# A change to a kernel

A Trainium2 kernel in raw Bass. Each change is traced through the code before it is run; then its result is given, and at the end why.

## The inputs

The reference program's inputs, by name, type and shape:

~~~text
x: float32 [32, 32, 128]
itok_B_0_63: int32 [32]
itok_B_0_2: int32 [32]
itok_B_0_7: int32 [32]
L0_cond_W: float32 [64, 128, 128]
L0_cond_b: float32 [64, 128]
L1_cond_W1: float32 [128, 32]
L1_cond_b1: float32 [32]
L1_cond_v: float32 [32]
L2_cond_weight: float32 [8, 128, 128]
L2_cond_bias: float32 [8, 128]
L3_cond_wi: float32 [512, 128]
L3_cond_wo: float32 [128, 512]
L3_cond_common_wi_a: float32 [16, 128]
L3_cond_common_wi_b: float32 [512, 16]
L3_cond_common_wo_a: float32 [16, 512]
L3_cond_common_wo_b: float32 [128, 16]
L3_cond_experts_wi_a: float32 [8, 16, 128]
L3_cond_experts_wi_b: float32 [8, 512, 16]
L3_cond_experts_wo_a: float32 [8, 16, 512]
L3_cond_experts_wo_b: float32 [8, 128, 16]
~~~

## The kernel

This version passes the check below. Parts that the changes do not touch are left out, as marked.

~~~python
from contextlib import ExitStack
import concourse.bass as bass
from concourse import mybir
F32 = mybir.dt.float32
F32R = mybir.dt.float32r
I32 = mybir.dt.int32
ALU = mybir.AluOpType
ACT = mybir.ActivationFunctionType
AX_X = mybir.AxisListType.X
P = 128
ALPHA = 2.0
NEG_INF = -1e30
def build_program(nc, x, cat_ids, type_ids, expert_ids, W0, b0, W1, b1, v, W2, b2, wi, wo,
                  cwi_a, cwi_b, cwo_a, cwo_b, ewi_a, ewi_b, ewo_a, ewo_b, out):
    B, S, D = x.shape
    NCAT = W0.shape[0]
    A = W1.shape[1]
    E = W2.shape[0]
    F = wi.shape[0]
    R = cwi_a.shape[0]
    Q = P // S
    NT = B // Q
    NG = NT // 2
    GB = 2 * Q
    HT = NT // 2
    HB = B // 2
    HN = HT * P
    NC = F // P
    assert D == P and S == 32 and A == 32 and E * R == P and HN == 512 and NT == 8 and NC == 4
    KB = NCAT + E
    DYN = 4
    PG = 2
    with ExitStack() as ctx:
        def sb(name, shape, dt=F32):
            return ctx.enter_context(nc.sbuf_tensor(name, shape, dt))
        def sem(name):
            return ctx.enter_context(nc.semaphore(name))
        bank = [ctx.enter_context(nc.psum_tensor(f"bank{i}", [P, 512], F32)) for i in range(8)]
        TURN = [bank[0], bank[1], bank[0], bank[1]]
        MIX = [bank[2], bank[3], bank[2], bank[2]]
        LOW2, OUT = bank[3], bank[4]
        RING = [bank[5], bank[6], bank[7]]
        ident = sb("ident", [P, P])
        quad = sb("quad", [P, Q, S])
# ... lines 45 to 48 left out
        krow = sb("krow", [KB, 1])
        oh_ids = sb("oh_ids", [KB, B], I32)
        oh_idf = sb("oh_idf", [KB, B])
        onehot = sb("onehot", [KB, NT, Q, S])
        ty_ids = sb("ty_ids", [P, B], I32)
# ... lines 54 to 67 left out
        ex_ids = sb("ex_ids", [P, B], I32)
        ex_f = sb("ex_f", [P, B])
        ex_off = sb("ex_off", [P, B])
        ex_le = sb("ex_le", [P, B])
        ex_mask = sb("ex_mask", [P, B])
        bias_rows = sb("bias_rows", [KB, 2 * D])
        w0_sb = sb("w0_sb", [P, B, D])
        w1_sb = sb("w1_sb", [P, A])
        b1_sb = sb("b1_sb", [P, 1])
        v_sb = sb("v_sb", [P, 1])
        v_blocks = sb("v_blocks", [P, Q, S])
        w2_nat = sb("w2_nat", [P, E, D])
        w2_t = sb("w2_t", [P, E, D])
        w2_sel = sb("w2_sel", [P, B, D])
        wi_nat = sb("wi_nat", [P, NC, D])
        wo_nat = sb("wo_nat", [P, P, NC])
        cwi_a_sb = sb("cwi_a_sb", [R, D])
        cwi_b_nat = sb("cwi_b_nat", [P, NC, R])
        cwo_a_sb = sb("cwo_a_sb", [R, P, NC])
        cwo_b_nat = sb("cwo_b_nat", [P, R])
        ewi_a_nat = sb("ewi_a_nat", [P, D])
# ... lines 89 to 91 left out
        ewo_b_nat = sb("ewo_b_nat", [P, E, R])
# ... lines 93 to 96 left out
        x0 = sb("x0", [P, NT, D])
        x0b = sb("x0b", [P, NT, D])
        b2tok = sb("b2tok", [P, NT, D])
        x0_t = sb("x0_t", [P, NT, P])
        x1 = sb("x1", [P, NT, D + 2])
        x1_t = sb("x1_t", [P, NT, P])
# ... lines 103 to 114 left out
        x3 = sb("x3", [P, NT, D])
# ... lines 116 to 122 left out
        mlp_t = [sb(f"mlp_t{h}", [P, HN]) for h in range(2)]
        out_sb = sb("out_sb", [P, NT, D])
        x_in = [sem(f"x_in{h}") for h in range(2)]
        w0_in = [sem(f"w0_in{g}") for g in range(NG)]
        w0_in_pool = [sem(f"w0_in_pool{g}") for g in range(NG)]
        oh_in, ty_in, ex_in, w1_in, b1_in, v_in, w2_in, bias_in = (sem(n) for n in (
            "oh_in", "ty_in", "ex_in", "w1_in", "b1_in", "v_in", "w2_in", "bias_in"))
        wi_in, wo_in, cwi_in, cwo_in, ewi_a_in, ewi_b_in, ewo_a_in, ewo_b_in = (sem(n) for n in (
            "wi_in", "wo_in", "cwi_in", "cwo_in", "ewi_a_in", "ewi_b_in", "ewo_a_in", "ewo_b_in"))
        out_done = sem("out_done")
        ident_zeroed, ident_ready, quad_step, quad_ready, rows_ready, bias_zeroed, ones_ready, x2b_ready = (
            sem(n) for n in ("ident_zeroed", "ident_ready", "quad_step", "quad_ready", "rows_ready",
                             "bias_zeroed", "ones_ready", "x2b_ready"))
        ewi_b_ready = sem("ewi_b_ready")
        x0_turned, x1_turned, x2_turned, x3_turned = (sem(f"x{k}_turned") for k in range(4))
        w2_turned, cb_turned, prep_turned, bias_spread = (sem(n) for n in (
# ... lines 139 to 141 left out
        low_done, hid_done, low2_done, mlp_done, mlp_turned = (sem(n) for n in (
            "low_done", "hid_done", "low2_done", "mlp_done", "mlp_turned"))
        x0_t_ready, x1_t_ready, x2_t_ready, x3_hi_ready = (sem(n) for n in (
            "x0_t_ready", "x1_t_ready", "x2_t_ready", "x3_hi_ready"))
        w2_t_act, w2_sel_act, prep_hi, b2tok_ready, attn_ready, exp_ready = (sem(n) for n in (
            "w2_t_act", "w2_sel_act", "prep_hi", "b2tok_ready", "attn_ready", "exp_ready"))
        low_hi_ready, hid_hi_ready, low2_hi_ready, mlp_copied = (sem(n) for n in (
            "low_hi_ready", "hid_hi_ready", "low2_hi_ready", "mlp_copied"))
        idf_ready, onehot_ready, ex_step, ex_ready, dist_step, dist_ready, ty_step, mask_step = (
            sem(n) for n in ("idf_ready", "onehot_ready", "ex_step", "ex_ready", "dist_step",
                             "dist_ready", "ty_step", "mask_step"))
        mask_ready, cnt_step, cnt_ready, v_ready, cb_ready, prep_lo, x0b_ready = (sem(n) for n in (
            "mask_ready", "cnt_step", "cnt_ready", "v_ready", "cb_ready", "prep_lo", "x0b_ready"))
        w2_t_dve, w2_sel_dve, x1_ready, masked, top_ready, below_ready, below_t_ready = (sem(n) for n in (
            "w2_t_dve", "w2_sel_dve", "x1_ready", "masked", "top_ready", "below_ready", "below_t_ready"))
        probs_ready, den_ready, rden_ready, x2_ready, x3_ready, x3_lo_ready = (sem(n) for n in (
            "probs_ready", "den_ready", "rden_ready", "x2_ready", "x3_ready", "x3_lo_ready"))
        hid_used = sem("hid_used")
        low_m, low_lo_ready, hid_lo_ready, low2_m, low2_lo_ready, out_ready = (sem(n) for n in (
            "low_m", "low_lo_ready", "hid_lo_ready", "low2_m", "low2_lo_ready", "out_ready"))
        def tiles(g):
            return slice(2 * g, 2 * g + 2)
        def group_bank(b, w=P):
            return b[:, 0:2 * w].rearrange("p (t n) -> p t n", t=2)
        x_tok = x.rearrange("b s d -> (b s) d").rearrange("(t p) d -> p t d", p=P)
        out_tok = out.rearrange("b s d -> (b s) d").rearrange("(t p) d -> p t d", p=P)
        cat_row = cat_ids.rearrange("(o b) -> o b", o=1)
        type_row = type_ids.rearrange("(o b) -> o b", o=1)
        expert_row = expert_ids.rearrange("(o b) -> o b", o=1)
        def gather_w0(eng, regs, b_first, n, landed):
            eng.load(regs[:n], cat_row[0:1, b_first:b_first + n])
            for k in range(n):
                cat = eng.snap(regs[k], min_val=0, max_val=NCAT - 1)
                b = b_first + k
                eng.dma_start(w0_sb[:, b, :], W0[bass.ds(cat, 1), :, :].rearrange("o d h -> (o d) h"))\
                   .then_inc(landed[b // GB], 16)
        block = ctx.enter_context(nc.Block())
        @block.sync
        def _(sp):
            regs = [sp.alloc_register(f"sp_cat{k}") for k in range(DYN)]
            sp.dma_start(x0[:, 0:HT, :], x_tok[:, 0:HT, :]).then_inc(x_in[0], 16)
            for g in range(NG):
                gather_w0(sp, regs, GB * g, 4, w0_in)
                gather_w0(sp, regs, GB * g + 4, GB - 4 - PG, w0_in)
                if g == 1:
                    sp.dma_start(x0[:, HT:NT, :], x_tok[:, HT:NT, :]).then_inc(x_in[1], 16)
                    sp.dma_start(wi_nat[:, :, :], wi.rearrange("(p c) d -> p c d", c=NC)).then_inc(wi_in, 16)
                    sp.dma_start(wo_nat[:, :, :], wo.rearrange("d (p c) -> d p c", c=NC)).then_inc(wo_in, 16)
            for h in range(2):
                sp.wait_ge(out_ready, h + 1)
                t = slice(HT * h, HT * h + HT)
                sp.dma_start(out_tok[:, t, :], out_sb[:, t, :]).then_inc(out_done, 16)
            sp.wait_ge(out_done, 32)
        @block.gpsimd
        def _(pool):
            regs = [pool.alloc_register(f"pool_cat{k}") for k in range(PG)]
            pool.memset(ident[:, :], 0.0).then_inc(ident_zeroed, 1)
            pool.wait_ge(ident_zeroed, 1)
            pool.affine_select(out=ident[:, :], in_=ident[:, :], compare_op=ALU.not_equal, fill=1.0, base=0,
                               pattern=[[-1, P]], channel_multiplier=1).then_inc(ident_ready, 1)
            gather_w0(pool, regs, GB - PG, PG, w0_in_pool)
            pool.memset(bias_rows[:, :], 0.0).then_inc(bias_zeroed, 1)
            pool.iota(prow[:, :], [[0, 1]], 0, channel_multiplier=1,
                      allow_small_or_imprecise_dtypes=True).then_inc(rows_ready, 1)
            pool.iota(krow[0:NCAT, :], [[0, 1]], 0, channel_multiplier=1,
                      allow_small_or_imprecise_dtypes=True).then_inc(rows_ready, 1)
            pool.wait_ge(rows_ready, 2)
            pool.iota(krow[NCAT:KB, :], [[0, 1]], 0, channel_multiplier=1,
                      allow_small_or_imprecise_dtypes=True).then_inc(rows_ready, 1)
            pool.wait_ge(rows_ready, 3)
            pool.iota(dist_all[:, :, :], [[S, Q], [1, S]], 0, channel_multiplier=-1,
                      allow_small_or_imprecise_dtypes=True).then_inc(rows_ready, 1)
            pool.memset(quad[:, :, :], 1.0).then_inc(quad_step, 1)
            pool.wait_ge(quad_step, 1)
            pool.affine_select(out=quad[:, :, :], in_=quad[:, :, :], compare_op=ALU.is_ge, fill=0.0, base=0,
                               pattern=[[-S, Q], [0, S]], channel_multiplier=1).then_inc(quad_step, 1)
            pool.wait_ge(quad_step, 2)
            pool.affine_select(out=quad[:, :, :], in_=quad[:, :, :], compare_op=ALU.is_ge, fill=0.0, base=S - 1,
                               pattern=[[S, Q], [0, S]], channel_multiplier=-1).then_inc(quad_ready, 1)
            pool.memset(x1[:, :, D:D + 2], 1.0).then_inc(ones_ready, 1)
            gather_w0(pool, regs, 2 * GB - PG, PG, w0_in_pool)
            pool.dma_start(ewi_b_nat[:, :, :, :], ewi_b.rearrange("e (p c) r -> p e c r", c=NC)).then_inc(ewi_b_in, 16)
            pool.dma_start(ewo_a_nat[:, :, :], ewo_a.rearrange("e r (p c) -> (e r) p c", c=NC)).then_inc(ewo_a_in, 16)
            pool.dma_start(ewo_b_nat[:, :, :], ewo_b.rearrange("e d r -> d e r")).then_inc(ewo_b_in, 16)
            pool.dma_start(cwo_a_sb[:, :, :], cwo_a.rearrange("r (p c) -> r p c", c=NC)).then_inc(cwo_in, 16)
            pool.dma_start(cwo_b_nat[:, :], cwo_b).then_inc(cwo_in, 16)
            for g in range(2, NG):
                gather_w0(pool, regs, GB * g + GB - PG, PG, w0_in_pool)
            pool.wait_ge(ewi_b_in, 16)
            pool.tensor_copy(ewi_b_sb[:, :, :, :].rearrange("p c e r -> p e c r"), ewi_b_nat[:, :, :, :])\
                .then_inc(ewi_b_ready, 1)
            for g in range(NG):
                pool.wait_ge(b2tok_ready, g + 1)
                pool.wait_ge(x2_ready, 2 * (g + 1))
                pool.tensor_tensor(x2b[:, tiles(g), :], x2[:, tiles(g), :], b2tok[:, tiles(g), :],
                                   ALU.add).then_inc(x2b_ready, 1)
        @block.tensor
        def _(pe):
# ... lines 240 to 255 left out
            def turn_w2(n, b):
                for k in range(4):
                    mm = pe.transpose(b[:, k * P:k * P + P], w2_nat[:, 4 * n + k, :], ident[:, :])
                mm.then_inc(w2_turned, 1)
# ... lines 260 to 264 left out
                                       w[:, Q * t + q, :], start=True, stop=True)
                mm.then_inc(done, 1)
            def layer0(g):
                pe.wait_ge(w0_in[g], 16 * (GB - PG))
                pe.wait_ge(w0_in_pool[g], 16 * PG)
                pe.wait_ge(x0_t_ready, g + 1)
                rows_times(x0_t, w0_sb, g, l0_done)
            def turn_x1(g):
                pe.wait_ge(x1_ready, g + 1)
                turn_x(x1, g, TURN[g], x1_turned)
# ... lines 275 to 294 left out
            def turn_x2(g):
                pe.wait_ge(x2_ready, 2 * (g + 1))
                turn_x(x2, g, TURN[g], x2_turned)
            def layer2(g):
                pe.wait_ge(x2_t_ready, g + 1)
                pe.wait_ge(w2_sel_act, (g + 1) * GB // 2)
                pe.wait_ge(w2_sel_dve, (g + 1) * GB // 2)
                rows_times(x2_t, w2_sel, g, l2_done)
            def turn_x3(g):
                pe.wait_ge(x3_ready, g + 1)
                turn_x(x3, g, TURN[g], x3_turned)
# ... lines 306 to 321 left out
            def low_rank(h):
                wait_ring(h, 0)
                pe.wait_ge(x3_hi_ready, 2 * (h + 1))
                pe.wait_ge(x3_lo_ready, 2 * (h + 1))
                three(ring(h, 0), "small", 0, half(x3_hi, h), half(x3_lo, h), True, True).then_inc(low_done, 1)
            def hidden_dense(h, c):
                wait_ring(h, c + 1)
                three(ring(h, c + 1), "wi", c, half(x3_hi, h), half(x3_lo, h), True, False)
# ... lines 330 to 342 left out
                    mm.then_inc(low2_done, 1)
            def out_dense(h, c):
                if c == 0 and h == 1:
                    pe.wait_ge(out_ready, 1)
                mm = three(OUT[:, :], "wo", c, hid_hi[c][:, :], hid_lo[c][:, :], c == 0, False)
                mm.then_inc(hid_used, 1)
            def out_expert(h):
                pe.wait_ge(low2_hi_ready, h + 1)
                pe.wait_ge(low2_lo_ready, h + 1)
                three(OUT[:, :], "small", 1, low_hi[1][h][:, :], low_lo[1][h][:, :], False, True)\
                    .then_inc(mlp_done, 1)
            def turn_mlp(h):
                pe.wait_ge(mlp_copied, h + 1)
                for k in range(HT):
                    mm = pe.transpose(OUT[:, k * P:k * P + P], mlp_t[h][:, k * P:k * P + P], ident[:, :])
                mm.then_inc(mlp_turned, 1)
            pe.wait_ge(ident_ready, 1)
            turn_x0(0, bank[5], 0)
            turn_x0(1, bank[4], 0)
            pe.wait_ge(w2_in, 16)
            turn_w2(0, bank[6])
            turn_w2(1, bank[7])
            pe.wait_ge(onehot_ready, 2)
            pe.wait_ge(bias_in, 32)
            spread_bias(0, bank[0])
            spread_bias(1, bank[1])
            layer0(0)
            pe.wait_ge(cwi_in, 32)
            pe.wait_ge(ewi_a_in, 16)
            pe.wait_ge(x0b_ready, 2)
            pe.wait_ge(b2tok_ready, 2)
            turn_x1(0)
            attn_product(0)
            layer0(1)
            pe.wait_ge(x0_t_ready, 2)
            for c in range(NC):
                mm = pe.transpose(bank[4][0:R, c * P:c * P + P], cwi_b_nat[:, c, :], ident[:, :])
            mm.then_inc(cb_turned, 1)
            score_product(0)
            turn_x1(1)
            attn_product(1)
            pe.wait_ge(x_in[1], 16)
            turn_x0(2, bank[5], 0)
            turn_x0(3, bank[5], 256)
            score_product(1)
            pe.wait_ge(wi_in, 16)
            pe.wait_ge(cb_ready, 1)
            pe.wait_ge(w2_t_act, 1)
            for c in range(NC):
                pe.matmul(bank[6][:, c * P:c * P + P], wi_nat[:, c, :], ident[:, :], start=True, stop=False)
                mm = pe.matmul(bank[6][:, c * P:c * P + P], cwi_a_sb[:, :], cb_t[:, c, :], start=False, stop=True)
            mm.then_inc(prep_turned, 1)
            pool_rows(0)
            pe.wait_ge(ewi_b_ready, 1)
            pe.wait_ge(w2_t_dve, 1)
            for c in range(NC):
                mm = pe.transpose(bank[7][:, c * P:c * P + P], ewi_b_sb[:, c, :, :].rearrange("p e r -> p (e r)"), ident[:, :])
            mm.then_inc(prep_turned, 1)
# ... lines 401 to 425 left out
            low_rank(0)
            hidden_dense(0, 0)
            hidden_dense(0, 1)
            pe.wait_ge(x3_lo_ready, 2)
            pe.wait_ge(onehot_ready, 2)
            spread_bias(2, bank[0])
            spread_bias(3, bank[1])
            layer0(2)
            hidden_low(0, 0)
            hidden_low(0, 1)
            pe.wait_ge(x1_ready, 3)
            layer0(3)
            hidden_dense(0, 2)
            hidden_low(0, 2)
            pe.wait_ge(x0b_ready, 4)
            pe.wait_ge(b2tok_ready, 4)
            turn_x1(2)
            out_low(0, 0)
            out_dense(0, 0)
            turn_x1(3)
            attn_product(2)
            hidden_dense(0, 3)
            hidden_low(0, 3)
            pe.wait_ge(attn_ready, 3)
            attn_product(3)
            out_low(0, 1)
            pe.wait_ge(attn_ready, 4)
            score_product(2)
            out_dense(0, 1)
            pe.wait_ge(masked, 3)
            score_product(3)
            out_low(0, 2)
            out_low(0, 3)
            pe.wait_ge(masked, 4)
            pool_rows(2)
            out_dense(0, 2)
            pe.wait_ge(x2_ready, 6)
            pool_rows(3)
            turn_x2(2)
            out_dense(0, 3)
            pe.wait_ge(x2_ready, 8)
            layer2(2)
            turn_x2(3)
            out_expert(0)
            pe.wait_ge(x3_ready, 3)
            layer2(3)
            turn_x3(2)
            turn_x3(3)
            turn_mlp(0)
            low_rank(1)
            for c in range(2):
                hidden_dense(1, c)
            for c in range(2):
                hidden_low(1, c)
            hidden_dense(1, 2)
            hidden_low(1, 2)
            out_low(1, 0)
            out_dense(1, 0)
            hidden_dense(1, 3)
            hidden_low(1, 3)
            out_low(1, 1)
            out_low(1, 2)
            out_dense(1, 1)
            out_low(1, 3)
            out_dense(1, 2)
            out_dense(1, 3)
            out_expert(1)
            turn_mlp(1)
        @block.scalar
        def _(act):
            regs = [act.alloc_register(f"act_ex{k}") for k in range(DYN)]
            def copy_turned(dst, b, g, col, turned, ready):
                act.wait_ge(turned, g + 1)
                act.copy(dst[:, tiles(g), :].rearrange("p t n -> p (t n)"), b[:, col:col + 2 * P]).then_inc(ready, 1)
# ... lines 500 to 505 left out
            def keep_b2(g, b):
                act.wait_ge(x0b_ready, g + 1)
                act.copy(b2tok[:, tiles(g), :], b[:, :].rearrange("p (t n) -> p t n", t=2)[:, :, D:2 * D])\
                   .then_inc(b2tok_ready, 1)
            def attn_tanh(g):
                act.wait_ge(attn_in, g + 1)
                act.activation(attn[:, tiles(g), :].rearrange("p t l -> p (t l)"), MIX[g][:, 0:2 * S], ACT.Tanh,
                               bias=b1_sb[:, :]).then_inc(attn_ready, 1)
            def exp_scores(g):
                act.wait_ge(below_t_ready, g + 1)
                act.activation(probs_t[:, tiles(g), :].rearrange("p t l -> p (t l)"),
                               below_t[:, tiles(g), :].rearrange("p t l -> p (t l)"), ACT.Exp).then_inc(exp_ready, 1)
# ... lines 518 to 526 left out
            def hidden_high(h, c):
                act.wait_ge(hid_done, 4 * h + c + 1)
                if h == 1:
                    act.wait_ge(hid_used, c + 1)
                act.activation(hid_hi[c][:, :], RING[(5 * h + c + 1) % 3][:, :], ACT.Relu).then_inc(hid_hi_ready, 1)
            def copy_mlp(h):
                act.wait_ge(mlp_done, h + 1)
                act.copy(mlp_t[h][:, :], OUT[:, :]).then_inc(mlp_copied, 1)
            act.dma_start(oh_ids[0:NCAT, :], cat_row.partition_broadcast(NCAT)).then_inc(oh_in, 16)
            act.dma_start(oh_ids[NCAT:KB, :], expert_row.partition_broadcast(E)).then_inc(oh_in, 16)
            act.dma_start(w2_nat[:, :, :], W2.rearrange("e o h -> o e h")).then_inc(w2_in, 16)
            act.wait_ge(bias_zeroed, 1)
            act.dma_start(bias_rows[0:NCAT, 0:D], b0).then_inc(bias_in, 16)
            act.dma_start(bias_rows[NCAT:KB, D:2 * D], b2).then_inc(bias_in, 16)
            act.dma_start(w1_sb[:, :], W1).then_inc(w1_in, 16)
            for q in range(Q):
                act.dma_start(b1_sb[q * S:q * S + S, :], b1.rearrange("(a o) -> a o", o=1)).then_inc(b1_in, 16)
                act.dma_start(v_sb[q * S:q * S + S, :], v.rearrange("(a o) -> a o", o=1)).then_inc(v_in, 16)
            act.dma_start(ty_ids[:, :], type_row.partition_broadcast(P)).then_inc(ty_in, 16)
            act.dma_start(ex_ids[:, :], expert_row.partition_broadcast(P)).then_inc(ex_in, 16)
            act.dma_start(cwi_a_sb[:, :], cwi_a).then_inc(cwi_in, 16)
            act.dma_start(cwi_b_nat[:, :, :], cwi_b.rearrange("(p c) r -> p c r", c=NC)).then_inc(cwi_in, 16)
            act.dma_start(ewi_a_nat[:, :], ewi_a.rearrange("e r d -> (e r) d")).then_inc(ewi_a_in, 16)
            copy_turned(x0_t, bank[5], 0, 0, x0_turned, x0_t_ready)
            copy_turned(x0_t, bank[4], 1, 0, x0_turned, x0_t_ready)
            act.wait_ge(w2_turned, 1)
            act.copy(w2_t[:, 0:4, :].rearrange("p e n -> p (e n)"), bank[6][:, :]).then_inc(w2_t_act, 1)
            keep_b2(0, bank[0])
            keep_b2(1, bank[1])
            act.wait_ge(w2_t_act, 1)
            act.wait_ge(w2_t_dve, 1)
            select_w2(0)
            copy_turned(x1_t, TURN[0], 0, 0, x1_turned, x1_t_ready)
            act.wait_ge(b1_in, 64)
            attn_tanh(0)
            select_w2(1)
            copy_turned(x1_t, TURN[1], 1, 0, x1_turned, x1_t_ready)
            attn_tanh(1)
            act.wait_ge(x0_turned, 4)
            copy_turned(x0_t, bank[5], 2, 0, x0_turned, x0_t_ready)
            copy_turned(x0_t, bank[5], 3, 256, x0_turned, x0_t_ready)
            exp_scores(0)
            prep_high(0, "wi", bank[6], NC * P)
            exp_scores(1)
# ... lines 571 to 578 left out
            select_w2(2)
            select_w2(3)
            low_high(0, 0, low_m, low_hi_ready)
            keep_b2(2, bank[0])
            keep_b2(3, bank[1])
            hidden_high(0, 0)
            hidden_high(0, 1)
            copy_turned(x1_t, TURN[2], 2, 0, x1_turned, x1_t_ready)
            hidden_high(0, 2)
            copy_turned(x1_t, TURN[3], 3, 0, x1_turned, x1_t_ready)
            attn_tanh(2)
            hidden_high(0, 3)
            attn_tanh(3)
            exp_scores(2)
            exp_scores(3)
            copy_turned(x2_t, TURN[2], 2, 0, x2_turned, x2_t_ready)
# ... lines 595 to 605 left out
        def _(dve):
# ... lines 607 to 675 left out
            def low_low(k, h, hi_ready, ready):
                dve.wait_ge(hi_ready, h + 1)
                dve.tensor_tensor(low_lo[k][h][:, :], low[k][h][:, :], low_hi[k][h][:, :].bitcast(F32), ALU.subtract)\
                   .then_inc(ready, 1)
# ... lines 680 to 682 left out
                                         in1=hid_hi[c][:, :].bitcast(F32), op0=ALU.max, op1=ALU.subtract)\
                   .then_inc(hid_lo_ready, 1)
            def finish(h):
                t = slice(HT * h, HT * h + HT)
                dve.wait_ge(mlp_turned, h + 1)
                dve.tensor_tensor(out_sb[:, t, :], OUT[:, :].rearrange("p (t n) -> p t n", t=HT), x3[:, t, :],
                                  ALU.add).then_inc(out_ready, 1)
            dve.wait_ge(oh_in, 32)
            dve.tensor_copy(oh_idf[:, :], oh_ids[:, :]).then_inc(idf_ready, 1)
            dve.wait_ge(idf_ready, 1)
            dve.wait_ge(rows_ready, 4)
            for h in range(2):
                dve.tensor_scalar(onehot[:, HT * h:HT * h + HT, :, :].rearrange("p t q s -> p (t q) s"),
                                  oh_idf[:, HB * h:HB * h + HB].unsqueeze(2).to_broadcast([KB, HB, S]),
                                  krow[:, :], None, ALU.is_equal).then_inc(onehot_ready, 1)
            add_b0(0, bank[0])
            add_b0(1, bank[1])
            dve.wait_ge(w2_turned, 2)
            dve.tensor_copy(w2_t[:, 4:8, :].rearrange("p e n -> p (e n)"), bank[7][:, :]).then_inc(w2_t_dve, 1)
            dve.wait_ge(quad_ready, 1)
            dve.wait_ge(v_in, 64)
            dve.tensor_scalar(v_blocks[:, :, :], quad[:, :, :], v_sb[:, :], None, ALU.mult).then_inc(v_ready, 1)
            dve.tensor_tensor(dist_own[:, :, :], dist_all[:, :, :], quad[:, :, :], ALU.mult).then_inc(dist_step, 1)
            dve.wait_ge(dist_step, 1)
            dve.tensor_reduce(dist[:, :], dist_own[:, :, :].rearrange("p q l -> p l q"), AX_X, ALU.add)\
               .then_inc(dist_ready, 1)
            dve.wait_ge(ty_in, 16)
            dve.tensor_copy(ty_f[:, :, :].rearrange("p t q -> p (t q)"), ty_ids[:, :]).then_inc(ty_step, 1)
            dve.wait_ge(ty_step, 1)
# ... lines 712 to 730 left out
            for n, part in enumerate((hide_a, hide_b, hide_c)):
                dve.tensor_tensor(part[:, :, :], is_ty[:, n, :].unsqueeze(2).to_broadcast([P, NT, S]),
                                  hide[:, n, :].unsqueeze(1).to_broadcast([P, NT, S]), ALU.mult).then_inc(mask_step, 1)
            dve.wait_ge(mask_step, 5)
            dve.tensor_tensor(hide_ab[:, :, :], hide_a[:, :, :], hide_b[:, :, :], ALU.add).then_inc(mask_step, 1)
            dve.wait_ge(mask_step, 7)
            dve.tensor_tensor(mask[:, :, :], hide_ab[:, :, :], hide_c[:, :, :], ALU.add).then_inc(mask_ready, 1)
            make_x1(0)
            dve.wait_ge(cnt_step, 2)
            dve.tensor_scalar(cnt_b[:, :], is_ty[:, 0, :], seen[:, 0:1], None, ALU.mult).then_inc(cnt_step, 1)
            dve.wait_ge(cnt_step, 3)
            dve.scalar_tensor_tensor(out=cnt_a[:, :], in0=is_ty[:, 1, :], scalar=seen[:, 1:2], in1=cnt_b[:, :],
# ... lines 743 to 750 left out
            dve.wait_ge(ex_step, 2)
            dve.tensor_scalar(ex_le[:, :], ex_off[:, :], 0.0, ALPHA, ALU.is_le, ALU.mult).then_inc(ex_step, 1)
            dve.wait_ge(ex_step, 3)
            dve.scalar_tensor_tensor(out=ex_mask[:, :], in0=ex_off[:, :], scalar=float(1 - R), in1=ex_le[:, :],
                                     op0=ALU.is_ge, op1=ALU.mult).then_inc(ex_ready, 1)
            dve.wait_ge(w2_t_act, 1)
            dve.wait_ge(w2_t_dve, 1)
            select_w2(0)
            make_x1(1)
            dve.wait_ge(cb_turned, 1)
            dve.tensor_scalar(cb_t[:, 0:NC, :].rearrange("r c n -> r (c n)"), bank[4][0:R, :], ALPHA, None, ALU.mult)\
               .then_inc(cb_ready, 1)
# ... lines 763 to 784 left out
            mask_low(0, 0, RING[0], low_done, low_m)
            select_w2(2)
            low_low(0, 0, low_hi_ready, low_lo_ready)
            add_b0(2, bank[0])
            add_b0(3, bank[1])
            make_x1(2)
            hidden_lo(0, 0)
            make_x1(3)
            hidden_lo(0, 1)
            select_w2(3)
            hidden_lo(0, 2)
            hidden_lo(0, 3)
            below_top(2)
            below_top(3)
            block_probs(2)
            block_probs(3)
# ... lines 801 to 805 left out
            make_x3(3)
            x3_low(2)
            x3_low(3)
            finish(0)
            mask_low(0, 1, RING[2], low_done, low_m)
            low_low(0, 1, low_hi_ready, low_lo_ready)
            for c in range(NC):
                hidden_lo(1, c)
            mask_low(1, 1, LOW2, low2_done, low2_m)
            low_low(1, 1, low2_hi_ready, low2_lo_ready)
            finish(1)
_INS = ["x", "itok_B_0_63", "itok_B_0_2", "itok_B_0_7", "L0_cond_W", "L0_cond_b", "L1_cond_W1", "L1_cond_b1",
# ... lines 818 to 820 left out
def kernel(**inputs):
# ... lines 822 to 827 left out
    for name in _INS:
        a = _np.ascontiguousarray(inputs[name])
        arrays[f"in_{name}_dram"] = a
        args.append(nc.dram_tensor(f"in_{name}_dram", a.shape, _mybir.dt.from_np(a.dtype), kind="ExternalInput").ap())
    shape = tuple(_np.shape(inputs["x"]))
    args.append(nc.dram_tensor("out_0_dram", shape, _mybir.dt.from_np(_np.dtype("float32")), kind="ExternalOutput").ap())
# ... lines 834 to 837 left out
~~~

## The check

Each version is built for the chip and then run in the instruction-level simulator with its race detector on. The run must end, and the outputs must be finite and agree with the reference within bounds. A version can fail by a data race, a semaphore race, a deadlock, NaN or inf, wrong values, a read of memory that it has not written, or a refusal by the build. The simulator fills memory that was never written with NaN and refuses most reads of bytes that still belong to an earlier tile. The race detector takes semaphore waits and drains, with what follows from them, as order. Queue order serves between TensorE's matmuls and transposes, except in the row-tile case below; on another engine it does not order a compute instruction's write after an earlier compute instruction's read, whatever the distance. It also counts as data races, when nothing orders them, two engines on one PSUM bank and 32-partition quadrant, reads included; two matmuls from different row tiles of one tiling mode into one bank and quadrant; and two Pool instructions in which different Q7 cores both read or both write the same 16 partitions, the cores being counted from each operand's start partition. A wait on an engine's compute instruction covers its earlier compute instructions. Most reads of SBUF or PSUM bytes last written under another tensor's name are refused, padding included.

## Change 1, to the kernel above

~~~diff
--- before.py
+++ after.py
@@ -36,6 +36,7 @@
         def sem(name):
             return ctx.enter_context(nc.semaphore(name))
         bank = [ctx.enter_context(nc.psum_tensor(f"bank{i}", [P, 512], F32)) for i in range(8)]
+        BIAS = [bank[0], bank[1], bank[3], bank[4]]
         TURN = [bank[0], bank[1], bank[0], bank[1]]
         MIX = [bank[2], bank[3], bank[2], bank[2]]
         LOW2, OUT = bank[3], bank[4]
@@ -70,6 +71,7 @@
         ex_off = sb("ex_off", [P, B])
         ex_le = sb("ex_le", [P, B])
         ex_mask = sb("ex_mask", [P, B])
+        warm = sb("warm", [1, 1])
         bias_rows = sb("bias_rows", [KB, 2 * D])
         w0_sb = sb("w0_sb", [P, B, D])
         w1_sb = sb("w1_sb", [P, A])
@@ -130,9 +132,10 @@
         wi_in, wo_in, cwi_in, cwo_in, ewi_a_in, ewi_b_in, ewo_a_in, ewo_b_in = (sem(n) for n in (
             "wi_in", "wo_in", "cwi_in", "cwo_in", "ewi_a_in", "ewi_b_in", "ewo_a_in", "ewo_b_in"))
         out_done = sem("out_done")
-        ident_zeroed, ident_ready, quad_step, quad_ready, rows_ready, bias_zeroed, ones_ready, x2b_ready = (
+        ident_zeroed, ident_ready, quad_step, quad_ready, rows_ready, ones_ready, x2b_ready = (
             sem(n) for n in ("ident_zeroed", "ident_ready", "quad_step", "quad_ready", "rows_ready",
-                             "bias_zeroed", "ones_ready", "x2b_ready"))
+                             "ones_ready", "x2b_ready"))
+        bias_zeroed, warm_done = sem("bias_zeroed"), sem("warm_done")
         ewi_b_ready = sem("ewi_b_ready")
         x0_turned, x1_turned, x2_turned, x3_turned = (sem(f"x{k}_turned") for k in range(4))
         w2_turned, cb_turned, prep_turned, bias_spread = (sem(n) for n in (
@@ -168,8 +171,8 @@
         cat_row = cat_ids.rearrange("(o b) -> o b", o=1)
         type_row = type_ids.rearrange("(o b) -> o b", o=1)
         expert_row = expert_ids.rearrange("(o b) -> o b", o=1)
-        def gather_w0(eng, regs, b_first, n, landed):
-            eng.load(regs[:n], cat_row[0:1, b_first:b_first + n])
+        def gather_w0(eng, regs, ids, b_first, n, landed):
+            eng.load(regs[:n], ids[0:1, b_first:b_first + n])
             for k in range(n):
                 cat = eng.snap(regs[k], min_val=0, max_val=NCAT - 1)
                 b = b_first + k
@@ -178,20 +181,22 @@
         block = ctx.enter_context(nc.Block())
         @block.sync
         def _(sp):
-            regs = [sp.alloc_register(f"sp_cat{k}") for k in range(DYN)]
+            regs = [sp.alloc_register(f"sp_cat{k}") for k in range(GB)]
+            sp.dma_start(oh_ids[0:NCAT, :], cat_row.partition_broadcast(NCAT)).then_inc(oh_in, 16)
             sp.dma_start(x0[:, 0:HT, :], x_tok[:, 0:HT, :]).then_inc(x_in[0], 16)
-            for g in range(NG):
-                gather_w0(sp, regs, GB * g, 4, w0_in)
-                gather_w0(sp, regs, GB * g + 4, GB - 4 - PG, w0_in)
-                if g == 1:
-                    sp.dma_start(x0[:, HT:NT, :], x_tok[:, HT:NT, :]).then_inc(x_in[1], 16)
-                    sp.dma_start(wi_nat[:, :, :], wi.rearrange("(p c) d -> p c d", c=NC)).then_inc(wi_in, 16)
-                    sp.dma_start(wo_nat[:, :, :], wo.rearrange("d (p c) -> d p c", c=NC)).then_inc(wo_in, 16)
+            gather_w0(sp, regs, cat_row, 0, GB - PG, w0_in)
+            sp.wait_ge(oh_in, 32)
+            gather_w0(sp, regs, oh_ids, GB, GB - PG, w0_in)
+            sp.dma_start(wi_nat[:, :, :], wi.rearrange("(p c) d -> p c d", c=NC)).then_inc(wi_in, 16)
+            sp.dma_start(wo_nat[:, :, :], wo.rearrange("d (p c) -> d p c", c=NC)).then_inc(wo_in, 16)
+            for g in range(2, NG):
+                gather_w0(sp, regs, oh_ids, GB * g, GB, w0_in)
             for h in range(2):
-                sp.wait_ge(out_ready, h + 1)
-                t = slice(HT * h, HT * h + HT)
-                sp.dma_start(out_tok[:, t, :], out_sb[:, t, :]).then_inc(out_done, 16)
-            sp.wait_ge(out_done, 32)
+                for k in range(2):
+                    g = 2 * h + k
+                    sp.wait_ge(out_ready, g + 1)
+                    sp.dma_start(out_tok[:, tiles(g), :], out_sb[:, tiles(g), :]).then_inc(out_done, 16)
+            sp.wait_ge(out_done, 16 * NG)
         @block.gpsimd
         def _(pool):
             regs = [pool.alloc_register(f"pool_cat{k}") for k in range(PG)]
@@ -199,16 +204,16 @@
             pool.wait_ge(ident_zeroed, 1)
             pool.affine_select(out=ident[:, :], in_=ident[:, :], compare_op=ALU.not_equal, fill=1.0, base=0,
                                pattern=[[-1, P]], channel_multiplier=1).then_inc(ident_ready, 1)
-            gather_w0(pool, regs, GB - PG, PG, w0_in_pool)
-            pool.memset(bias_rows[:, :], 0.0).then_inc(bias_zeroed, 1)
+            pool.iota(krow[0:NCAT, :], [[0, 1]], 0, channel_multiplier=1,
+                      allow_small_or_imprecise_dtypes=True).then_inc(rows_ready, 1)
+            pool.wait_ge(rows_ready, 1)
+            pool.iota(krow[NCAT:KB, :], [[0, 1]], 0, channel_multiplier=1,
+                      allow_small_or_imprecise_dtypes=True).then_inc(rows_ready, 1)
+            gather_w0(pool, regs, cat_row, GB - PG, PG, w0_in_pool)
+            pool.dma_start(x0[:, HT:NT, :], x_tok[:, HT:NT, :]).then_inc(x_in[1], 16)
+            pool.wait_ge(rows_ready, 2)
             pool.iota(prow[:, :], [[0, 1]], 0, channel_multiplier=1,
                       allow_small_or_imprecise_dtypes=True).then_inc(rows_ready, 1)
-            pool.iota(krow[0:NCAT, :], [[0, 1]], 0, channel_multiplier=1,
-                      allow_small_or_imprecise_dtypes=True).then_inc(rows_ready, 1)
-            pool.wait_ge(rows_ready, 2)
-            pool.iota(krow[NCAT:KB, :], [[0, 1]], 0, channel_multiplier=1,
-                      allow_small_or_imprecise_dtypes=True).then_inc(rows_ready, 1)
-            pool.wait_ge(rows_ready, 3)
             pool.iota(dist_all[:, :, :], [[S, Q], [1, S]], 0, channel_multiplier=-1,
                       allow_small_or_imprecise_dtypes=True).then_inc(rows_ready, 1)
             pool.memset(quad[:, :, :], 1.0).then_inc(quad_step, 1)
@@ -218,15 +223,17 @@
             pool.wait_ge(quad_step, 2)
             pool.affine_select(out=quad[:, :, :], in_=quad[:, :, :], compare_op=ALU.is_ge, fill=0.0, base=S - 1,
                                pattern=[[S, Q], [0, S]], channel_multiplier=-1).then_inc(quad_ready, 1)
-            pool.memset(x1[:, :, D:D + 2], 1.0).then_inc(ones_ready, 1)
-            gather_w0(pool, regs, 2 * GB - PG, PG, w0_in_pool)
+            gather_w0(pool, regs, cat_row, 2 * GB - PG, PG, w0_in_pool)
+            pool.dma_start(w2_nat[:, :, :], W2.rearrange("e o h -> o e h")).then_inc(w2_in, 16)
             pool.dma_start(ewi_b_nat[:, :, :, :], ewi_b.rearrange("e (p c) r -> p e c r", c=NC)).then_inc(ewi_b_in, 16)
+            pool.dma_start(cwi_b_nat[:, :, :], cwi_b.rearrange("(p c) r -> p c r", c=NC)).then_inc(cwi_in, 16)
+            pool.dma_start(cwi_a_sb[:, :], cwi_a).then_inc(cwi_in, 16)
+            pool.dma_start(ewo_b_nat[:, :, :], ewo_b.rearrange("e d r -> d e r")).then_inc(ewo_b_in, 16)
+            pool.dma_start(ewi_a_nat[:, :], ewi_a.rearrange("e r d -> (e r) d")).then_inc(ewi_a_in, 16)
+            pool.dma_start(cwo_b_nat[:, :], cwo_b).then_inc(cwo_in, 16)
             pool.dma_start(ewo_a_nat[:, :, :], ewo_a.rearrange("e r (p c) -> (e r) p c", c=NC)).then_inc(ewo_a_in, 16)
-            pool.dma_start(ewo_b_nat[:, :, :], ewo_b.rearrange("e d r -> d e r")).then_inc(ewo_b_in, 16)
             pool.dma_start(cwo_a_sb[:, :, :], cwo_a.rearrange("r (p c) -> r p c", c=NC)).then_inc(cwo_in, 16)
-            pool.dma_start(cwo_b_nat[:, :], cwo_b).then_inc(cwo_in, 16)
-            for g in range(2, NG):
-                gather_w0(pool, regs, GB * g + GB - PG, PG, w0_in_pool)
+            pool.dma_start(ex_ids[:, :], expert_row.partition_broadcast(P)).then_inc(ex_in, 16)
             pool.wait_ge(ewi_b_in, 16)
             pool.tensor_copy(ewi_b_sb[:, :, :, :].rearrange("p c e r -> p e c r"), ewi_b_nat[:, :, :, :])\
                 .then_inc(ewi_b_ready, 1)
@@ -265,8 +272,11 @@
                                        w[:, Q * t + q, :], start=True, stop=True)
                 mm.then_inc(done, 1)
             def layer0(g):
-                pe.wait_ge(w0_in[g], 16 * (GB - PG))
-                pe.wait_ge(w0_in_pool[g], 16 * PG)
+                if g < 2:
+                    pe.wait_ge(w0_in[g], 16 * (GB - PG))
+                    pe.wait_ge(w0_in_pool[g], 16 * PG)
+                else:
+                    pe.wait_ge(w0_in[g], 16 * GB)
                 pe.wait_ge(x0_t_ready, g + 1)
                 rows_times(x0_t, w0_sb, g, l0_done)
             def turn_x1(g):
@@ -343,7 +353,7 @@
                     mm.then_inc(low2_done, 1)
             def out_dense(h, c):
                 if c == 0 and h == 1:
-                    pe.wait_ge(out_ready, 1)
+                    pe.wait_ge(mlp_copied, 2)
                 mm = three(OUT[:, :], "wo", c, hid_hi[c][:, :], hid_lo[c][:, :], c == 0, False)
                 mm.then_inc(hid_used, 1)
             def out_expert(h):
@@ -352,49 +362,55 @@
                 three(OUT[:, :], "small", 1, low_hi[1][h][:, :], low_lo[1][h][:, :], False, True)\
                     .then_inc(mlp_done, 1)
             def turn_mlp(h):
-                pe.wait_ge(mlp_copied, h + 1)
-                for k in range(HT):
-                    mm = pe.transpose(OUT[:, k * P:k * P + P], mlp_t[h][:, k * P:k * P + P], ident[:, :])
-                mm.then_inc(mlp_turned, 1)
+                pe.wait_ge(x3_lo_ready, NG)
+                for g in (2 * h, 2 * h + 1):
+                    pe.wait_ge(mlp_copied, g + 1)
+                    if h == 1:
+                        pe.wait_ge(out_ready, g - 1)
+                    for k in range(2):
+                        t = 2 * (g % 2) + k
+                        mm = pe.transpose(TURN[g][:, k * P:k * P + P], mlp_t[h][:, t * P:t * P + P], ident[:, :])
+                    mm.then_inc(mlp_turned, 1)
             pe.wait_ge(ident_ready, 1)
             turn_x0(0, bank[5], 0)
-            turn_x0(1, bank[4], 0)
-            pe.wait_ge(w2_in, 16)
-            turn_w2(0, bank[6])
-            turn_w2(1, bank[7])
+            turn_x0(1, bank[6], 0)
             pe.wait_ge(onehot_ready, 2)
             pe.wait_ge(bias_in, 32)
-            spread_bias(0, bank[0])
-            spread_bias(1, bank[1])
+            for g, b in enumerate(BIAS):
+                spread_bias(g, b)
+            pe.wait_ge(x0_t_ready, 1)
+            turn_x0(2, bank[5], 0)
+            turn_x0(3, bank[5], 256)
             layer0(0)
+            pe.wait_ge(w2_in, 16)
+            pe.wait_ge(x0_t_ready, 2)
+            turn_w2(0, bank[7])
+            turn_w2(1, bank[6])
+            pe.wait_ge(x0b_ready, 4)
+            pe.wait_ge(b2tok_ready, 4)
+            turn_x1(0)
+            pe.wait_ge(w1_in, 16)
+            attn_product(0)
+            layer0(1)
             pe.wait_ge(cwi_in, 32)
             pe.wait_ge(ewi_a_in, 16)
-            pe.wait_ge(x0b_ready, 2)
-            pe.wait_ge(b2tok_ready, 2)
-            turn_x1(0)
-            attn_product(0)
-            layer0(1)
-            pe.wait_ge(x0_t_ready, 2)
             for c in range(NC):
                 mm = pe.transpose(bank[4][0:R, c * P:c * P + P], cwi_b_nat[:, c, :], ident[:, :])
             mm.then_inc(cb_turned, 1)
             score_product(0)
             turn_x1(1)
             attn_product(1)
-            pe.wait_ge(x_in[1], 16)
-            turn_x0(2, bank[5], 0)
-            turn_x0(3, bank[5], 256)
             score_product(1)
             pe.wait_ge(wi_in, 16)
             pe.wait_ge(cb_ready, 1)
-            pe.wait_ge(w2_t_act, 1)
+            pe.wait_ge(w2_t_dve, 1)
             for c in range(NC):
                 pe.matmul(bank[6][:, c * P:c * P + P], wi_nat[:, c, :], ident[:, :], start=True, stop=False)
                 mm = pe.matmul(bank[6][:, c * P:c * P + P], cwi_a_sb[:, :], cb_t[:, c, :], start=False, stop=True)
             mm.then_inc(prep_turned, 1)
             pool_rows(0)
             pe.wait_ge(ewi_b_ready, 1)
-            pe.wait_ge(w2_t_dve, 1)
+            pe.wait_ge(w2_t_act, 1)
             for c in range(NC):
                 mm = pe.transpose(bank[7][:, c * P:c * P + P], ewi_b_sb[:, c, :, :].rearrange("p e r -> p (e r)"), ident[:, :])
             mm.then_inc(prep_turned, 1)
@@ -426,69 +442,60 @@
             low_rank(0)
             hidden_dense(0, 0)
             hidden_dense(0, 1)
-            pe.wait_ge(x3_lo_ready, 2)
-            pe.wait_ge(onehot_ready, 2)
-            spread_bias(2, bank[0])
-            spread_bias(3, bank[1])
+            hidden_dense(0, 2)
             layer0(2)
             hidden_low(0, 0)
-            hidden_low(0, 1)
             pe.wait_ge(x1_ready, 3)
             layer0(3)
-            hidden_dense(0, 2)
+            hidden_low(0, 1)
+            pe.wait_ge(x3_lo_ready, 2)
+            turn_x1(2)
             hidden_low(0, 2)
-            pe.wait_ge(x0b_ready, 4)
-            pe.wait_ge(b2tok_ready, 4)
-            turn_x1(2)
-            out_low(0, 0)
-            out_dense(0, 0)
             turn_x1(3)
             attn_product(2)
-            hidden_dense(0, 3)
-            hidden_low(0, 3)
+            out_low(0, 0)
             pe.wait_ge(attn_ready, 3)
             attn_product(3)
-            out_low(0, 1)
+            out_dense(0, 0)
             pe.wait_ge(attn_ready, 4)
             score_product(2)
-            out_dense(0, 1)
+            hidden_dense(0, 3)
             pe.wait_ge(masked, 3)
             score_product(3)
+            hidden_low(0, 3)
+            out_low(0, 1)
             out_low(0, 2)
-            out_low(0, 3)
             pe.wait_ge(masked, 4)
             pool_rows(2)
-            out_dense(0, 2)
+            out_low(0, 3)
+            out_dense(0, 1)
             pe.wait_ge(x2_ready, 6)
             pool_rows(3)
             turn_x2(2)
-            out_dense(0, 3)
+            out_dense(0, 2)
             pe.wait_ge(x2_ready, 8)
             layer2(2)
             turn_x2(3)
-            out_expert(0)
+            out_dense(0, 3)
             pe.wait_ge(x3_ready, 3)
             layer2(3)
             turn_x3(2)
+            out_expert(0)
             turn_x3(3)
+            low_rank(1)
+            for c in range(3):
+                hidden_dense(1, c)
             turn_mlp(0)
-            low_rank(1)
-            for c in range(2):
-                hidden_dense(1, c)
-            for c in range(2):
+            for c in range(3):
                 hidden_low(1, c)
-            hidden_dense(1, 2)
-            hidden_low(1, 2)
             out_low(1, 0)
             out_dense(1, 0)
             hidden_dense(1, 3)
             hidden_low(1, 3)
-            out_low(1, 1)
-            out_low(1, 2)
-            out_dense(1, 1)
-            out_low(1, 3)
-            out_dense(1, 2)
-            out_dense(1, 3)
+            for c in range(1, NC):
+                out_low(1, c)
+            for c in range(1, NC):
+                out_dense(1, c)
             out_expert(1)
             turn_mlp(1)
         @block.scalar
@@ -531,40 +538,37 @@
                 act.activation(hid_hi[c][:, :], RING[(5 * h + c + 1) % 3][:, :], ACT.Relu).then_inc(hid_hi_ready, 1)
             def copy_mlp(h):
                 act.wait_ge(mlp_done, h + 1)
-                act.copy(mlp_t[h][:, :], OUT[:, :]).then_inc(mlp_copied, 1)
-            act.dma_start(oh_ids[0:NCAT, :], cat_row.partition_broadcast(NCAT)).then_inc(oh_in, 16)
-            act.dma_start(oh_ids[NCAT:KB, :], expert_row.partition_broadcast(E)).then_inc(oh_in, 16)
-            act.dma_start(w2_nat[:, :, :], W2.rearrange("e o h -> o e h")).then_inc(w2_in, 16)
+                for k in range(2):
+                    c = slice(2 * P * k, 2 * P * (k + 1))
+                    act.copy(mlp_t[h][:, c], OUT[:, c]).then_inc(mlp_copied, 1)
+            act.wait_ge(ones_ready, 1)
+            act.activation(warm[:, :], x1[0:1, 0, D:D + 1], ACT.Exp).then_inc(warm_done, 1)
             act.wait_ge(bias_zeroed, 1)
             act.dma_start(bias_rows[0:NCAT, 0:D], b0).then_inc(bias_in, 16)
+            act.dma_start(oh_ids[NCAT:KB, :], expert_row.partition_broadcast(E)).then_inc(oh_in, 16)
             act.dma_start(bias_rows[NCAT:KB, D:2 * D], b2).then_inc(bias_in, 16)
+            act.dma_start(ty_ids[:, :], type_row.partition_broadcast(P)).then_inc(ty_in, 16)
             act.dma_start(w1_sb[:, :], W1).then_inc(w1_in, 16)
-            for q in range(Q):
-                act.dma_start(b1_sb[q * S:q * S + S, :], b1.rearrange("(a o) -> a o", o=1)).then_inc(b1_in, 16)
-                act.dma_start(v_sb[q * S:q * S + S, :], v.rearrange("(a o) -> a o", o=1)).then_inc(v_in, 16)
-            act.dma_start(ty_ids[:, :], type_row.partition_broadcast(P)).then_inc(ty_in, 16)
-            act.dma_start(ex_ids[:, :], expert_row.partition_broadcast(P)).then_inc(ex_in, 16)
-            act.dma_start(cwi_a_sb[:, :], cwi_a).then_inc(cwi_in, 16)
-            act.dma_start(cwi_b_nat[:, :, :], cwi_b.rearrange("(p c) r -> p c r", c=NC)).then_inc(cwi_in, 16)
-            act.dma_start(ewi_a_nat[:, :], ewi_a.rearrange("e r d -> (e r) d")).then_inc(ewi_a_in, 16)
+            act.dma_start(b1_sb[:, :], b1.rearrange("(u a o) -> u a o", u=1, o=1).to_broadcast([Q, A, 1])).then_inc(b1_in, 16)
+            act.dma_start(v_sb[:, :], v.rearrange("(u a o) -> u a o", u=1, o=1).to_broadcast([Q, A, 1])).then_inc(v_in, 16)
             copy_turned(x0_t, bank[5], 0, 0, x0_turned, x0_t_ready)
-            copy_turned(x0_t, bank[4], 1, 0, x0_turned, x0_t_ready)
+            copy_turned(x0_t, bank[6], 1, 0, x0_turned, x0_t_ready)
+            for g, b in enumerate(BIAS):
+                keep_b2(g, b)
+            act.wait_ge(x0_turned, 4)
+            copy_turned(x0_t, bank[5], 2, 0, x0_turned, x0_t_ready)
+            copy_turned(x0_t, bank[5], 3, 256, x0_turned, x0_t_ready)
             act.wait_ge(w2_turned, 1)
-            act.copy(w2_t[:, 0:4, :].rearrange("p e n -> p (e n)"), bank[6][:, :]).then_inc(w2_t_act, 1)
-            keep_b2(0, bank[0])
-            keep_b2(1, bank[1])
+            act.copy(w2_t[:, 0:4, :].rearrange("p e n -> p (e n)"), bank[7][:, :]).then_inc(w2_t_act, 1)
+            copy_turned(x1_t, TURN[0], 0, 0, x1_turned, x1_t_ready)
             act.wait_ge(w2_t_act, 1)
             act.wait_ge(w2_t_dve, 1)
             select_w2(0)
-            copy_turned(x1_t, TURN[0], 0, 0, x1_turned, x1_t_ready)
-            act.wait_ge(b1_in, 64)
+            act.wait_ge(b1_in, 16)
             attn_tanh(0)
             select_w2(1)
             copy_turned(x1_t, TURN[1], 1, 0, x1_turned, x1_t_ready)
             attn_tanh(1)
-            act.wait_ge(x0_turned, 4)
-            copy_turned(x0_t, bank[5], 2, 0, x0_turned, x0_t_ready)
-            copy_turned(x0_t, bank[5], 3, 256, x0_turned, x0_t_ready)
             exp_scores(0)
             prep_high(0, "wi", bank[6], NC * P)
             exp_scores(1)
@@ -579,16 +583,14 @@
             select_w2(2)
             select_w2(3)
             low_high(0, 0, low_m, low_hi_ready)
-            keep_b2(2, bank[0])
-            keep_b2(3, bank[1])
             hidden_high(0, 0)
             hidden_high(0, 1)
             copy_turned(x1_t, TURN[2], 2, 0, x1_turned, x1_t_ready)
             hidden_high(0, 2)
             copy_turned(x1_t, TURN[3], 3, 0, x1_turned, x1_t_ready)
             attn_tanh(2)
+            attn_tanh(3)
             hidden_high(0, 3)
-            attn_tanh(3)
             exp_scores(2)
             exp_scores(3)
             copy_turned(x2_t, TURN[2], 2, 0, x2_turned, x2_t_ready)
@@ -683,25 +685,24 @@
                                          in1=hid_hi[c][:, :].bitcast(F32), op0=ALU.max, op1=ALU.subtract)\
                    .then_inc(hid_lo_ready, 1)
             def finish(h):
-                t = slice(HT * h, HT * h + HT)
-                dve.wait_ge(mlp_turned, h + 1)
-                dve.tensor_tensor(out_sb[:, t, :], OUT[:, :].rearrange("p (t n) -> p t n", t=HT), x3[:, t, :],
-                                  ALU.add).then_inc(out_ready, 1)
+                for g in (2 * h, 2 * h + 1):
+                    dve.wait_ge(mlp_turned, g + 1)
+                    dve.tensor_tensor(out_sb[:, tiles(g), :], group_bank(TURN[g]), x3[:, tiles(g), :],
+                                      ALU.add).then_inc(out_ready, 1)
+            dve.memset(x1[:, :, D:D + 2], 1.0).then_inc(ones_ready, 1)
+            dve.memset(bias_rows[:, :], 0.0).then_inc(bias_zeroed, 1)
             dve.wait_ge(oh_in, 32)
             dve.tensor_copy(oh_idf[:, :], oh_ids[:, :]).then_inc(idf_ready, 1)
             dve.wait_ge(idf_ready, 1)
-            dve.wait_ge(rows_ready, 4)
+            dve.wait_ge(rows_ready, 2)
             for h in range(2):
                 dve.tensor_scalar(onehot[:, HT * h:HT * h + HT, :, :].rearrange("p t q s -> p (t q) s"),
                                   oh_idf[:, HB * h:HB * h + HB].unsqueeze(2).to_broadcast([KB, HB, S]),
                                   krow[:, :], None, ALU.is_equal).then_inc(onehot_ready, 1)
-            add_b0(0, bank[0])
-            add_b0(1, bank[1])
-            dve.wait_ge(w2_turned, 2)
-            dve.tensor_copy(w2_t[:, 4:8, :].rearrange("p e n -> p (e n)"), bank[7][:, :]).then_inc(w2_t_dve, 1)
+            for g, b in enumerate(BIAS):
+                add_b0(g, b)
+            dve.wait_ge(rows_ready, 4)
             dve.wait_ge(quad_ready, 1)
-            dve.wait_ge(v_in, 64)
-            dve.tensor_scalar(v_blocks[:, :, :], quad[:, :, :], v_sb[:, :], None, ALU.mult).then_inc(v_ready, 1)
             dve.tensor_tensor(dist_own[:, :, :], dist_all[:, :, :], quad[:, :, :], ALU.mult).then_inc(dist_step, 1)
             dve.wait_ge(dist_step, 1)
             dve.tensor_reduce(dist[:, :], dist_own[:, :, :].rearrange("p q l -> p l q"), AX_X, ALU.add)\
@@ -735,6 +736,8 @@
             dve.tensor_tensor(hide_ab[:, :, :], hide_a[:, :, :], hide_b[:, :, :], ALU.add).then_inc(mask_step, 1)
             dve.wait_ge(mask_step, 7)
             dve.tensor_tensor(mask[:, :, :], hide_ab[:, :, :], hide_c[:, :, :], ALU.add).then_inc(mask_ready, 1)
+            dve.wait_ge(v_in, 16)
+            dve.tensor_scalar(v_blocks[:, :, :], quad[:, :, :], v_sb[:, :], None, ALU.mult).then_inc(v_ready, 1)
             make_x1(0)
             dve.wait_ge(cnt_step, 2)
             dve.tensor_scalar(cnt_b[:, :], is_ty[:, 0, :], seen[:, 0:1], None, ALU.mult).then_inc(cnt_step, 1)
@@ -753,10 +756,12 @@
             dve.wait_ge(ex_step, 3)
             dve.scalar_tensor_tensor(out=ex_mask[:, :], in0=ex_off[:, :], scalar=float(1 - R), in1=ex_le[:, :],
                                      op0=ALU.is_ge, op1=ALU.mult).then_inc(ex_ready, 1)
+            dve.wait_ge(w2_turned, 2)
+            dve.tensor_copy(w2_t[:, 4:8, :].rearrange("p e n -> p (e n)"), bank[6][:, :]).then_inc(w2_t_dve, 1)
+            make_x1(1)
             dve.wait_ge(w2_t_act, 1)
             dve.wait_ge(w2_t_dve, 1)
             select_w2(0)
-            make_x1(1)
             dve.wait_ge(cb_turned, 1)
             dve.tensor_scalar(cb_t[:, 0:NC, :].rearrange("r c n -> r (c n)"), bank[4][0:R, :], ALPHA, None, ALU.mult)\
                .then_inc(cb_ready, 1)
@@ -785,16 +790,14 @@
             mask_low(0, 0, RING[0], low_done, low_m)
             select_w2(2)
             low_low(0, 0, low_hi_ready, low_lo_ready)
-            add_b0(2, bank[0])
-            add_b0(3, bank[1])
             make_x1(2)
             hidden_lo(0, 0)
             make_x1(3)
             hidden_lo(0, 1)
             select_w2(3)
             hidden_lo(0, 2)
+            below_top(2)
             hidden_lo(0, 3)
-            below_top(2)
             below_top(3)
             block_probs(2)
             block_probs(3)
@@ -806,9 +809,9 @@
             make_x3(3)
             x3_low(2)
             x3_low(3)
-            finish(0)
             mask_low(0, 1, RING[2], low_done, low_m)
             low_low(0, 1, low_hi_ready, low_lo_ready)
+            finish(0)
             for c in range(NC):
                 hidden_lo(1, c)
             mask_low(1, 1, LOW2, low2_done, low2_m)
~~~

### Trace

1. The diff in order.
- `BIAS` = banks 0, 1, 3, 4; `warm` [1,1]; `warm_done`; `bias_zeroed` renamed only.
- `gather_w0` takes `ids`. SP has 8 registers, loads the category half of `oh_ids`, then gathers all of groups 2 and 3 from `oh_ids`. The output goes out in four DMAs.
- Pool: `krow` iotas first, then `x_in[1]`, `w2_in`, `cwi_in`, `ewi_a_in` and `ex_in` loads. Two memsets go to DVE.
- PE: all four bias spreads early; `turn_x0` banks 5, 6, 5, 5; `w2` halves swap banks 7 and 6; ring work reordered; `turn_mlp` goes to `TURN` banks by group.
- ACT: `warm`, single b1 and v DMAs, `keep_b2` four times, `copy_mlp` in halves.
- DVE: the memsets, four `add_b0`, moved `v_blocks`, `finish` by group.

2. Gathers. B=32, GB=8, PG=2. SP gives group 0 b=0..5 and group 1 b=8..13, with pool giving 6,7 and 14,15: 96 and 32, as `16 * (GB - PG)` and `16 * PG` ask. Groups 2 and 3 give 8 each on SP: 128 = `16 * GB`. Who writes `oh_ids` row 0 before SP reads it? SP's own DMA, and `sp.wait_ge(oh_in, 32)` is the full total of its two DMAs. The second is on ACT behind `bias_zeroed`, whose memset DVE issues with no wait ahead. No cycle. Whether a load takes 6 or 8 registers, or an SBUF row, no printed line limits.

3. Pool order. `krow[NCAT:KB, :]` starts at its own partition, so its cores differ from those of full-height instructions. `pool.wait_ge(rows_ready, 1)` follows the first `krow` iota and covers the ident work before it; `pool.wait_ge(rows_ready, 2)` stands before `prow`. Increments go 1, 2, then 3, 4. DVE waits 2 for `krow` and 4 ahead of its `dist_all` read, and `prow` is done by then too. Ordered.

4. Moved memsets and `warm`. `bias_rows` is zeroed on DVE, then ACT waits `bias_zeroed`. `warm` reads `x1[0:1, 0, D:D+1]` after `ones_ready`; by the tensor's width, `x1` columns D and D+1 are the ones columns. Nothing reads `warm`.

5. b1 and v. Source [4,32,1] by a zero step, destination [128,1]: 128 elements each, partition q*32+a getting b1[a], as the four old DMAs did. Waits fall from 64 to 16, one DMA each. The ranks differ; whether the builder takes that is not printed. The Trainium skill allows a broadcast source in a DMA ("DMA: Bandwidth & Descriptors").

6. Early banks. Bank 5: `turn_x0(0)`; ACT copies; `pe.wait_ge(x0_t_ready, 1)`; then groups 2 and 3 at columns 0 and 256. ACT reads only after `x0_turned` 4, so no read meets a PE write. Bank 6: `turn_x0(1)`, freed by `x0_t_ready` 2 before `turn_w2(1, bank[6])`. Bank 7 is fresh. ACT copies bank 7 at `w2_turned` 1, DVE copies bank 6 at 2. The prep in bank 6 now waits `w2_t_dve`, the prep in bank 7 `w2_t_act`: both waits swapped with the banks.

7. Bias banks 0, 1, 3, 4. `keep_b2` waits `x0b_ready` g+1, so DVE has left the bank. PE waits `x0b_ready` 4 and `b2tok_ready` 4 before `turn_x1(0)`, hence before banks 0, 1 and 3 are reused and before the transposes into bank 4. `layer0(0)` runs earlier; its bank is in unseen `rows_times`. The old order put `layer0(0)` ahead of the wait that freed banks 0 and 1, and `x1_ready` 3 between `layer0(2)` and `layer0(3)`, which fits MIX (bank 2 for group 0). Bank 2 is no bias bank.

8. Can `add_b0(2)` meet an unlanded second half of `x0`? `pe.wait_ge(x_in[1], 16)` is gone, and `spread_bias(2)` now precedes any second-half transpose on PE. `turn_x0(0)` never had a printed `x_in` wait beside it, so its body presumably holds one. `add_b0` is left out, and so is the line that would wait on `x_in`. In the old order PE's wait would have covered it through `bias_spread`. This stays open; the printed text neither closes nor breaks it.

9. First phase for deadlock. PE: `layer0(0)`, w2 turns, wait `b2tok_ready` 4. ACT reaches `keep_b2(3)` after two x0 copies and DVE's four adds, all fed by PE work already issued. DVE then makes `x1(0)`, copies bank 6 after `w2_turned` 2, and makes `x1(1)`, needing `layer0(1)`. That stands behind `attn_product(0)`, fed by ACT's `copy_turned(x1_t, TURN[0]...)`, now ahead of ACT's wait on `w2_t_dve`. No circle.

10. Middle phase. `hidden_dense(0, 2)` uses RING[3%3]=RING[0], after `low_rank(0)`; DVE's `mask_low(0, 0, ...)` is earlier than its later hidden work, so `wait_ring` can be met. `layer0(2)` loses the wait on `x3_lo_ready` 2, but `low_rank(0)` carries it. `hidden_low(0, 3)` comes after `masked` 3; DVE now runs `below_top(2)` before `hidden_lo(0, 3)`, which matches. `masked` 4 needs `hidden_lo(0, 3)`, which needs ACT's `hidden_high(0, 3)` after `attn_tanh(3)`; `attn_product(3)` is already issued. `turn_x1(3)` brings `x1_ready` 4 before `attn_product(2)` reuses bank 2.

11. `out_expert(0)` after `layer2(3)`. `layer2(3)` needs ACT's `x2_t` copy of group 3. ACT's place for `copy_mlp(0)` lies in left-out lines; a copy placed before that one would stop, but nothing printed places it so.

12. Last phase. `low_rank(1)` is RING[2], dense 0, 1, 2 are RING[0], [1], [2]. The last needs `mask_low(0, 1, RING[2], ...)`, now ahead of `finish(0)` on DVE; had `finish(0)` stayed first, `turn_mlp(0)` behind that dense would have closed a cycle. `turn_mlp(0)`: `x3_lo_ready` 4, `mlp_copied` 1 and 2, writes banks 0 and 1, `mlp_turned` 1, 2. `out_dense(1, 0)` waits `mlp_copied` 2, so ACT has left bank 4. `turn_mlp(1)`: `mlp_copied` 3 and `out_ready` 1 for bank 0, then 4 and 2 for bank 1. Group g=3 takes columns 2P..4P of `mlp_t[1]` and lands in tiles 6, 7. `finish` matches. Store total: 64 = `16 * NG`.

13. Weighing. Every printed reuse meets a wait. The riskiest new access is PE's write of banks 0 and 1 in `turn_mlp(1)` against DVE's `finish(0)`; `pe.wait_ge(out_ready, g - 1)` closes it. What remains rests on unseen lines: chiefly whether `add_b0` waits for `x_in[1]`, then the broadcast DMA's shape. The forecast is a pass.

Verdict before the run: it passes the check (chance of passing: 72 in 100).

### Result

The version passed the check.

## Why change 1 passed

A near version failed with a data race:

~~~text
RaceCondition: Single-core race (core 0)
WRITE(bias_rows) without proper synchronization with prior op READ(bias_rows) which is Activation instruction #1, but this WRITE is only synchronized with Activation instructions through #0. The current op is SDMA packets on HWDGE queue of Activation (qActDynamicHW) engines 0,1,2,3,4,5,6,7,8,9,10,11,12,13,14,15 (#0 on engine 0).
Prior Instruction I-783 : ACT Activation wait:S[bias_zeroed]>=1 out=[dt.float32@warm_set:[[1, 1], [1, 1]]] in=[dt.float32@bias_rows_set:[[256, 1], [1, 1]], 0, 1, 0] func=ActivationFunctionType.Exp  update:S[warm_done]++1
[cut]
~~~

From that version to this one (the hunks that bear on the fault; 6 others are left out):

~~~diff
--- before.py
+++ after.py
@@ -542,6 +542,7 @@
                     c = slice(2 * P * k, 2 * P * (k + 1))
                     act.copy(mlp_t[h][:, c], OUT[:, c]).then_inc(mlp_copied, 1)
+            act.wait_ge(ones_ready, 1)
+            act.activation(warm[:, :], x1[0:1, 0, D:D + 1], ACT.Exp).then_inc(warm_done, 1)
             act.wait_ge(bias_zeroed, 1)
-            act.activation(warm[:, :], bias_rows[0:1, 0:1], ACT.Exp).then_inc(warm_done, 1)
             act.dma_start(bias_rows[0:NCAT, 0:D], b0).then_inc(bias_in, 16)
             act.dma_start(oh_ids[NCAT:KB, :], expert_row.partition_broadcast(E)).then_inc(oh_in, 16)
~~~

The change adds an early `Exp` on ACT, and its operand is where it could most easily have broken. The next lines on ACT issue DMAs that write `bias_rows`. A DMA issued from a queue does not wait for that engine's earlier instruction to finish. The check states the deciding rule: the race detector takes semaphore waits and drains, with what follows from them, as order.

The near version's run shows this. It had `act.activation(warm[:, :], bias_rows[0:1, 0:1], ACT.Exp)`, followed directly by `act.dma_start(bias_rows[0:NCAT, 0:D], b0)`. The message names a `WRITE(bias_rows)` by SDMA packets on the Activation queue against the `READ(bias_rows)` of I-783, Activation instruction #1, with the write synchronized only through #0. The wait on `bias_zeroed` orders both after DVE's memset, but not the DMA after the read. The DMA with `b0` is the likely writer, since the message does not print its source.

This version reads `x1[0:1, 0, D:D + 1]` after `act.wait_ge(ones_ready, 1)`. DVE's memset writes those bytes before the increment, and no printed later line writes columns D and D+1. The `bias_rows` DMAs now have only the memset ahead of them, and `act.wait_ge(bias_zeroed, 1)` orders that. The body of `make_x1` is left out; the pass agrees with it leaving those columns alone.

On a chip. No chip run of this version is shown, and a pass in the simulator leaves that open.

The trace in hindsight. The forecast was right. Step 4 met the deciding operand: it shows that `warm` reads the ones columns and that `ones_ready` precedes the read. It did not look at the DMA writes that follow on ACT, and step 13 ranked "PE's write of banks 0 and 1" riskier, so the reasons cover the real risk only in part.

Step 1 is false in "`bias_zeroed` renamed only": the name stays `bias_zeroed`, its declaration moves, and its increment goes from Pool's memset to DVE's.

Recounted and right: 96 and 32, 128, the ring slots 2, 0, 1, 2, and 64.

Steps 7, 8, 10, 11 and 12 lean on left-out lines (in `rows_times`, `add_b0`, `wait_ring`, `below_top`, and ACT's place for `copy_mlp(0)`). The pass settles, for the simulator and builder, step 2's register loads, step 5's ranks and step 8's `x_in[1]` doubt.

To carry over. When a change adds an instruction that only warms an engine, check whether a DMA issued soon after from the same queue writes the bytes it reads; choose an operand that nothing later writes, or wait on the read's completion.
